# A change to a kernel

A Trainium2 kernel in raw Bass. Each change is traced through the code before it is run; then its result is given, and at the end why.

## The inputs

From the reference program:

~~~python
kernel_name = 'mk_conv_attn_hybrid_d2_conv_nchw128_r4_3943ef'
~~~

The reference program's inputs, by name, type and shape:

~~~text
x: float32 [16, 32, 16, 16]
L0_conv_weight_comp: float32 [32, 169]
L0_conv_kpe: float32 [1, 1, 51, 51]
L1_attn_Wq: float32 [32, 32]
L1_attn_bq: float32 [32]
L1_attn_Wk: float32 [32, 32]
L1_attn_bk: float32 [32]
L1_attn_Wv: float32 [32, 32]
L1_attn_bv: float32 [32]
L1_attn_Wo: float32 [32, 32]
L1_attn_bo: float32 [32]
L1_attn_Ws: float32 [32, 1]
L1_attn_bs: float32 [1]
L1_ffn_ffn_w1: float32 [33, 19, 32, 128]
L1_ffn_ffn_b1: float32 [33, 19, 128]
L1_ffn_ffn_w2: float32 [33, 19, 128, 32]
L1_ffn_ffn_b2: float32 [33, 19, 32]
L1_ffn_wq: float32 [33, 19, 32, 32]
L1_ffn_wk: float32 [33, 19, 32, 32]
L1_ffn_wv: float32 [33, 19, 32, 32]
L1_ffn_wo: float32 [33, 19, 32, 32]
L1_ffn_attn_mask: bool [33, 19]
L1_ffn_ffn_mask: bool [33, 19]
~~~

## The kernel

This version passes the check below. Parts that the changes do not touch are left out, as marked.

~~~python
import numpy as np
import concourse.bass as bass
from concourse import mybir
from contextlib import ExitStack
F32 = mybir.dt.float32
BF16 = mybir.dt.bfloat16
I32 = mybir.dt.int32
U32 = mybir.dt.uint32
U8 = mybir.dt.uint8
U16 = mybir.dt.uint16
ALU = mybir.AluOpType
ACT = mybir.ActivationFunctionType
AX = mybir.AxisListType
P = 128
B, C, HW = 16, 32, 16
S = HW * HW
NH = S // P
NG = B * C // P
GB = B // NG
KS = 51
R = KS // 2
YH = P // HW
# ... lines 23 to 29 left out
NOPS, NSTEPS, HID = 19, 33, 128
SCALE = float(np.float32(1.0 / np.sqrt(C)))
DECAY = float(np.exp(np.float32(-0.1)))
NEG = -1e30
# ... lines 34 to 46 left out
def constants():
    ident = np.eye(P, dtype=np.float32)
# ... lines 49 to 55 left out
    rows = np.arange(P)
# ... lines 57 to 59 left out
    rank = np.tile(NOPS - np.arange(NOPS, dtype=np.float32), (P, 1))
    c = {"constf": np.concatenate([blk.reshape(P, -1), col.reshape(P, -1), same.astype(np.float32), stepcode, rank], axis=1)}
    i = np.arange(S)[:, None]
    j = np.arange(S)[None, :]
# ... lines 64 to 71 stand in the diff
            chunk[k, q, k, q] = 1
    gather = np.repeat(chunk.transpose(1, 0, 2, 3), C, axis=0)
    c["gather"] = gather.reshape(P, NV * C)
    c["chosen"] = np.repeat(np.repeat(np.eye(NV, dtype=np.float32), GB, axis=0), C, axis=1)
# ... lines 76 to 78 left out
def build(nc, d):
    with ExitStack() as ctx:
        def sb(name, shape, dt=F32):
            return ctx.enter_context(nc.sbuf_tensor(name, shape, dt))
        def sem(name):
            return ctx.enter_context(nc.semaphore(name))
        constf = sb("constf", [P, NG * C + NG * B + P + NSTEPS + NOPS])
        ident = sb("ident", [P, P])[:, :]
# ... lines 87 to 94 left out
        stepcode = part(constf, NSTEPS)[0:NOPS, :]
# ... lines 96 to 107 stand in the diff
        xcc = sb("xcc", [P, C, NH, B])
# ... lines 109 to 124 left out
        dev = sb("dev", [P, NH * B])
# ... lines 126 to 131 stand in the diff
        sqT = sb("sqT", [P, NG, S])
# ... lines 133 to 138 left out
        hT = sb("hT", [P, NG, S])
        outT = sb("outT", [P, NG, S])
        qT = sb("qT", [P, NG, S])
        v = sb("v", [P, NH, B, C])
# ... lines 143 to 157 stand in the diff
        wl2 = sb("wl2", [C, GB * C + C + 1])
# ... lines 159 to 173 left out
        dmax = sb("dmax", [1, 1])
# ... lines 175 to 181 stand in the diff
        code = sb("code", [NOPS, NSTEPS])
# ... lines 183 to 187 left out
        top = sb("top", [1, 1])
# ... lines 189 to 204 stand in the diff
        s_gather, s_chosen, s_spread = sem("gather_loaded"), sem("chosen_loaded"), sem("spread_loaded")
        s_tabi, s_tabmove = sem("step_table_ready"), sem("step_table_moved")
        s_wA, s_wF, s_out = sem("step_attn_weights_loaded"), sem("step_ffn_weights_loaded"), sem("out_stored")
        s_dve = sem("dve_chain")
        s_zero = sem("pool_constants_written")
        s_filtD, s_filtP = sem("filter_rows_by_dve"), sem("filter_rows_by_pool")
        s_toep, s_toepA, s_toepD = sem("toeplitz_in_psum"), sem("toeplitz_copied_by_act"), sem("toeplitz_copied_by_dve")
        s_mean, s_xc, s_sq, s_vh, s_vhs, s_vp, s_std, s_rstd = (sem(n) for n in (
            "mean_in_psum", "x_centred", "x_squared", "half_vars_in_psum", "half_vars_copied", "vars_in_psum",
            "deviation_ready", "rstd_ready"))
        s_conv, s_convA, s_convD = sem("conv_in_psum"), sem("conv_scaled_by_act"), sem("conv_scaled_by_dve")
        s_lnc, s_lns, s_lnv, s_lnd, s_ln = (sem(n) for n in (
            "half_centred", "half_squared", "variance_ready", "ln_deviation_ready", "half_normed"))
        s_bd, s_bdv, s_spk, s_negm, s_vb = (sem(n) for n in (
            "block_weights_ready", "value_weights_ready", "spikes_ready", "mask_ready", "v_bias_added"))
        s_cen, s_rc, s_rq, s_rv, s_rd, s_ri1, s_ri2, s_ri3, s_rb, s_hlo, s_hhi, s_row0 = (sem(n) for n in (
            "centring_matrix_ready", "group_centred_in_psum", "group_squared", "group_variance_in_psum", "group_deviation_ready",
# ... lines 222 to 237 stand in the diff
                return
# ... lines 239 to 249 stand in the diff
        CBANK = (2, 2, 3, 3, 2, 3, 0, 1)
        CDRAIN = "AADDADAD"
        TOKENS = (4, 6)
# ... lines 253 to 256 left out
        CONVT = "DD"
# ... lines 258 to 266 stand in the diff
        K_PRE = K_WVO + 2
        K_CUR = K_PRE + NH
        K_Q = K_CUR + 1
        K_V = K_Q + 2 * NG
        K_CNT = K_V + NG
        K_RES = K_CNT + 1
        K_ATT = K_RES + NH
        STATIC = CONVT + PRE + RESY
        assert K_ATT + NG == len(STATIC)
        LATT = LPRE + ATTY
# ... lines 277 to 295 stand in the diff
                    n = count(who, self.owners[:k - RING + 1])
                    wait(pe, s_da if who == "A" else s_dd, self.a if who == "A" else self.d, n)
                elif k == 0:
                    wait(pe, s_da, self.a, 0)
                    wait(pe, s_dd, self.d, 0)
            def filled(self, eng, k):
                wait(eng, s_task, self.at, k + 1)
            def drained(self, eng, k):
                wait(eng, s_da, self.a, count("A", self.owners[:k]))
                wait(eng, s_dd, self.d, count("D", self.owners[:k]))
        st = Tasks(STATIC, y0=K_ATT)
        def rep(ap, n):
            p, m = ap.shape
            return ap.unsqueeze(1).broadcast_to([p, n, m])
        def flat(ap):
            names = "abcd"[:len(ap.shape) - 1]
            return ap.rearrange(f"p {' '.join(names)} -> p ({' '.join(names)})")
# ... lines 313 to 335 left out
        def _(sp):
            sp.dma_start(ident, d["identf"]).then_inc(s_id, 16)
            sp.dma_start(flat(wx[:, 0:1, :, :]), d["wx"][:, 0:NQ * HW]).then_inc(s_wx0, 16)
            sp.dma_start(flat(wx[:, 1:, :, :]), d["wx"][:, NQ * HW:]).then_inc(s_wx, 16)
# ... lines 340 to 344 left out
            sp.dma_start(flat(xin[:, :, :, :]).rearrange("p (h n) -> p h n", h=NH),
# ... lines 346 to 352 stand in the diff
            sp.wait_ge(s_tabi, 1)
# ... lines 354 to 358 left out
            reg_code, reg_op, reg_step, reg_kind, reg_r = (
# ... lines 360 to 386 left out
            for i in range(2):
                sp.wait_ge(s_fin, 2 * i + 1)
# ... lines 389 to 415 stand in the diff
            nc.gpsimd.memset(eps[:, :], 1e-5).then_inc(s_zero, 1)
            nc.gpsimd.memset(onesb[:, :], 1.0).then_inc(s_zero, 1)
# ... lines 418 to 429 stand in the diff
            for g in range(NG):
                wait(pool, s_da, 0, count("A", STATIC[:K_V + g + 1]))
# ... lines 432 to 446 stand in the diff
                pool.alloc_register("pool_" + n) for n in ("code", "op", "step", "kind", "round"))
            pool.reg_mov(reg_r, 1)
# ... lines 449 to 456 left out
                placed(nc.gpsimd, g).then_inc(s_ri3, 1)
# ... lines 458 to 469 stand in the diff
                pool.reg_alu(reg_kind, reg_code, 3, ALU.bitwise_and)
                b = pool.snap(reg_step, min_val=0, max_val=NSTEPS - 1)
# ... lines 472 to 479 stand in the diff
            pe.matmul(t.bank(k)[:, 0:cols], lhsT, rhs, start=True, stop=True).then_inc(s_task, 1)
        def transposed_pe(pe, k, src, h):
            st.fill_wait(pe, k)
            for g in range(NG):
                mm = pe.transpose(st.bank(k)[:, g * P:(g + 1) * P], flat(src[:, h, g * GB:(g + 1) * GB, :]), ident)
            mm.then_inc(s_task, 1)
        def strip(b):
            q = b % GB
# ... lines 488 to 572 stand in the diff
                for h in range(NH + 1):
                    if h:
                        pe.wait_ge(s_lnc, NH * n + h)
                    spare(SPAREB, SPARE)
            def spare(into, n):
                for i in range(n):
                    pe.matmul(into, ident[:, 0:P // 2].bitcast(BF16), constf[:, 0:2 * P].bitcast(BF16), start=True, stop=True)
            pe.wait_ge(s_zero, 1)
            for i in range(WARM):
                pe.matmul(bank[0][:, 0:2 * P], ones256[:, 0:P // 2].bitcast(BF16), ones256[:, :].bitcast(BF16), start=True, stop=True)
            def toeplitz(ck):
                for i in range(NT):
# ... lines 585 to 590 left out
                    if TBANK[n] in TBANK[:n]:
                        last = max(m for m in range(n) if TBANK[m] == TBANK[n])
# ... lines 593 to 665 left out
            for g in range(NG):
                mm = pe.matmul(st.bank(K_CUR)[0:B, 0:S], wsb[:, g, :], xt[:, g, :], start=(g == 0), stop=(g == NG - 1))
# ... lines 668 to 676 left out
            reg_att, reg_task, reg_da, reg_dd = (pe.alloc_register(n) for n in ("pe_att", "pe_task", "pe_da", "pe_dd"))
# ... lines 678 to 683 left out
            pe.reg_mov(reg_dd, count("D", STATIC))
            reg_code, reg_op, reg_step, reg_kind, reg_r = (
                pe.alloc_register("pe_" + n) for n in ("code", "op", "step", "kind", "round"))
            pe.reg_mov(reg_r, 1)
# ... lines 688 to 712 stand in the diff
                else:
                    pe.wait_ge(s_resD, g - 1)
                pe.matmul(bank[CENTREB[g]][:, 0:S], centre[:, :], outT[:, g, :], start=True, stop=True).then_inc(s_rc, 1)
            def variance(g):
                pe.wait_ge(s_rq, g + 1)
                for k in range(NV):
                    mm = pe.matmul(bank[VARB[g]][0:C, 0:C], gather[:, k, :], sqT[:, g, k * C:(k + 1) * C],
                                   start=(k == 0), stop=(k == NV - 1))
                mm.then_inc(s_rv, 1)
            def scale(g):
                if g == NG - 1:
                    pe.wait_ge(s_ri2, 1)
                else:
# ... lines 726 to 732 stand in the diff
            pe.reg_load(reg_op, opi[0:1, 0:1])
# ... lines 734 to 740 left out
            scale(0)
            scale(1)
            variance(2)
# ... lines 744 to 750 stand in the diff
                with pe.If(pe.snap(reg_next) != 0):
                    pe.reg_alu(reg_loads, reg_r, 16, ALU.mult)
                    loads = pe.snap(reg_loads)
                    pe.wait_ge(s_wA, loads)
                    for i in range(2):
                        pe.matmul(bank[into[i]][:, 0:P], wa[:, i * GB * C:(i + 1) * GB * C],
                                  rep(wa[:, (2 * GB + i) * C:(2 * GB + i + 1) * C], NG), start=True, stop=True).then_inc(s_wp, 1)
            weight_products(FIRSTP)
            with pe.While(lambda: pe.snap(reg_code) < NONE):
# ... lines 760 to 815 left out
                with pe.If(kind >= 2):
                    att = pe.snap(reg_att)
                    t = Tasks(LATT, pe.snap(reg_task), pe.snap(reg_da), pe.snap(reg_dd))
                    wp = pe.snap(reg_wp)
                    wait(pe, s_bd2, wp, 2)
                    pe.wait_ge(s_hlo, 2)
                    pe.wait_ge(s_hhi, 2)
                    def ahead():
# ... lines 824 to 843 stand in the diff
                    token0_row()
                    weigh_pe(pe, att, t, len(LPRE), NG - 1)
                    k = K_HF + GB + 1
                    t.drained(pe, k - 1)
                    outputs(t, k, (0, 1))
                    t.drained(pe, k)
# ... lines 850 to 855 left out
                with pe.If(kind == 2):
                    b = pe.snap(reg_step, min_val=0, max_val=NSTEPS - 1)
                    att = pe.snap(reg_att)
# ... lines 859 to 862 left out
                    pe.wait_ge(s_da, da)
                    pe.wait_ge(s_dd, dd)
# ... lines 865 to 887 stand in the diff
            def ln_act():
# ... lines 889 to 891 left out
                for h in range(NH):
                    hb = slice(h * B, (h + 1) * B)
                    act.wait_ge(s_lnv, h + 1)
                    nc.scalar.activation(dev[:, hb], var[:, hb], ACT.Sqrt, bias=eps[:, :], scale=1.0 / C).then_inc(s_lnd, 1)
# ... lines 896 to 901 left out
            def scale_conv(j):
                act.wait_ge(s_conv, j + 1)
                for cg in (2 * j, 2 * j + 1):
                    if CDRAIN[cg] == "A":
                        nc.scalar.activation(convr[:, cg, :], bank[CBANK[cg]][:, (cg % 2) * S:(cg % 2 + 1) * S], ACT.Copy,
                                             scale=rstd[:, cg:cg + 1]).then_inc(s_convA, 1)
# ... lines 908 to 946 left out
            def copy_values(t, k, g):
                t.filled(act, k)
                nc.scalar.activation(v[:, :, g * GB:(g + 1) * GB, :].rearrange("p h b c -> p h (b c)"),
                                     t.bank(k)[:, 0:S].rearrange("p (h n) -> p h n", h=NH), ACT.Copy).then_inc(s_da, 1)
# ... lines 951 to 988 left out
            with act.While(lambda: act.snap(reg_code) < NONE):
# ... lines 990 to 1021 left out
                r = act.snap(reg_r)
# ... lines 1023 to 1034 stand in the diff
                    t = Tasks(LATTF, act.snap(reg_task))
# ... lines 1036 to 1048 left out
        def _(dve):
            chain = {"base": 0, "n": 0}
            def link(ins):
                chain["n"] += 1
                ins.then_inc(s_dve, 1)
                dve.wait_ge(s_dve, chain["base"] + chain["n"])
# ... lines 1055 to 1163 left out
            with dve.If(dve.snap(reg_u) != 0):
                with dve.Fori(0, LIF_BLOCKS) as _i:
                    with dve.If(dve.snap(reg_u) != 0):
                        chain["base"], chain["n"] = dve.snap(reg_c), 0
# ... lines 1168 to 1170 left out
# ... lines 1171 to 1211 stand in the diff
# ... lines 1212 to 1214 left out
            def normed(g):
                dve.wait_ge(s_rb, g + 1)
                nc.vector.tensor_tensor(hT[:, g, :], bank[VARB[g]][:, S:2 * S], hT[:, g, :],
                                        ALU.mult).then_inc(s_hlo if g < 2 else s_hhi, 1)
# ... lines 1219 to 1227 left out
            reg_code, reg_op, reg_step, reg_kind, reg_r = (
# ... lines 1229 to 1243 left out
            reg_att, reg_task, reg_da, reg_dd = (dve.alloc_register(n) for n in ("dve_att", "dve_task", "dve_da", "dve_dd"))
            dve.reg_alu(reg_c, reg_c, chain["n"], ALU.add)
            dve.reg_mov(reg_att, B)
            reg_wp, reg_ffa, reg_ffd = (dve.alloc_register("dve_" + n) for n in ("weight_products", "ffn_act", "ffn_dve"))
            dve.reg_mov(reg_wp, 0)
            dve.reg_mov(reg_ffa, count("A", STATIC))
            dve.reg_mov(reg_ffd, count("D", STATIC))
            dve.reg_mov(reg_task, len(STATIC))
            dve.reg_mov(reg_da, count("A", STATIC))
# ... lines 1253 to 1275 stand in the diff
                    wp = dve.snap(reg_wp)
                    for i, (diagonal, scale) in enumerate(((bda, SCALE), (bdv, 1.0))):
                        dve.wait_ge(s_wp, wp + (i + 1))
                        block_diagonal(diagonal, bank[of[i]][:, 0:P], scale).then_inc(s_bd2, 1)
# ... lines 1280 to 1289 left out
            with dve.While(lambda: dve.snap(reg_code) < NONE):
# ... lines 1291 to 1338 left out
                with dve.If(kind >= 2):
                    att = dve.snap(reg_att)
                    chain["base"], chain["n"] = dve.snap(reg_c), 0
# ... lines 1342 to 1348 stand in the diff
                    b = dve.snap(reg_step, min_val=0, max_val=NSTEPS - 1)
                    chain["base"], chain["n"] = dve.snap(reg_c), 0
# ... lines 1351 to 1353 left out
                    normed_output(t, K_HF + GB, NG - 1, hT).then_inc(s_dd, 1)
# ... lines 1355 to 1377 left out
def kernel(**inputs):
# ... lines 1379 to 1385 left out
    def swapped(a):
        return _np.swapaxes(a, -1, -2)
    def tok(a):
        return a.reshape(B, C, S).transpose(2, 0, 1).reshape(S, B * C)
    def down(a):
        return _np.tile(a.reshape(1, -1), (P, 1))
    def reps(a):
        return _np.tile(a.reshape(C, -1), (GB, 1))
# ... lines 1394 to 1398 left out
    ff = {n: g["L1_ffn_" + n].reshape((steps,) + g["L1_ffn_" + n].shape[2:])
          for n in ("wq", "wk", "wv", "wo", "ffn_w1", "ffn_b1", "ffn_w2", "ffn_b2")}
    arrays = {
        "xtok": tok(g["x"]), "xrev": tok(g["x"][:, :, :, ::-1]),
        "wx": wc[:, :, columns].reshape(NCK, C8, NQ, HW, HW).transpose(3, 1, 0, 2, 4).reshape(P, NCK * NQ * HW),
        "kx": _np.repeat(kper[R - HW + 1:R + HW, R - HW + 1 + shifts].transpose(1, 0, 2), C8, axis=0).reshape(P, NB * HW),
        "wl1": _np.concatenate([reps(at["Wq"]), reps(at["Wk"]), reps(at["Ws"]), reps(at["bq"]),
# ... lines 1406 to 1413 stand in the diff
# ... lines 1414 to 1422 left out
~~~

## The check

Each version is built for the chip and then run in the instruction-level simulator with its race detector on. The run must end, and the outputs must be finite and agree with the reference within bounds. A version can fail by a data race, a semaphore race, a deadlock, NaN or inf, wrong values, a read of memory that it has not written, or a refusal by the build. The simulator fills memory that was never written with NaN and refuses most reads of bytes that still belong to an earlier tile.

## Change 1, to the kernel above

~~~diff
--- before.py
+++ after.py
@@ -64,8 +64,6 @@
     ok = ((j <= i) & (j >= i - 32)) | (j % 16 == 0) | (j < 4)
     m = np.where(ok, 0.0, NEG).astype(np.float32).reshape(NH, P, S).transpose(1, 0, 2)
     c["maskc"] = np.ascontiguousarray(m).reshape(P, NH * S)
-    mt = np.where(ok.T, 0.0, NEG).astype(np.float32).reshape(NH, P, S).transpose(1, 0, 2)
-    c["maskt"] = np.ascontiguousarray(mt).reshape(P, NH * S)
     chunk = np.zeros((NV, GB, NV, GB), np.float32)
     for k in range(NV):
         for q in range(GB):
@@ -96,12 +94,10 @@
         rank = part(constf, NOPS)[0:1, :]
         ones256 = sb("ones256", [P, P])
         onesb = sb("onesb", [B, P], BF16)
-        identb = sb("identb", [P, P], BF16)
-        onesq = sb("onesq", [P, P], BF16)
+        onesq = sb("onesq", [1, P], BF16)
         onesc = sb("onesc", [P, C])
         tiny = sb("tiny", [1, S], BF16)
         maskc = sb("maskc", [P, NH, S])
-        maskt = sb("maskt", [P, NH, S])
         eps = sb("eps", [P, 1])
         xin = sb("xin", [P, NH, B, C])
         xrev = sb("xrev", [P, NH, B, C])
@@ -126,6 +122,7 @@
         inv = sb("inv", [P, NH * B])
         table = sb("table", [1, 1])
         seen = sb("seen", [1, 1])
+        loaded = sb("loaded", [1, 1])
         xt = sb("xt", [P, NG, S])
         kt = sb("kt", [P, NG, S])
         centre = sb("centre", [P, P])
@@ -143,15 +140,12 @@
         relu = big[:, 0:GB * NG * S].rearrange("p (q g s) -> p q g s", q=GB, g=NG)
         probT = [big[:, (GB * NG + NH * i) * S:(GB * NG + NH * (i + 1)) * S].rearrange("p (h s) -> p h s", h=NH)
                  for i in range(B)]
-        halves = sb("halves", [P, B - GB, S])
+        NSH = 6
+        sh = [sb(f"shifted{i}", [P, NH, S]) for i in range(NSH)]
         nmax = sb("nmax", [P, B, NH])
-        rest = sb("rest", [P, B, NH])
-        parts = sb("parts", [P, NH, B, C], BF16)
-        mrow = sb("mrow", [P, NG, S], BF16)
         sinv = sb("sinv", [P, NG, S])
         yn = sb("yn", [P, NG, S])
         negm = sb("negm", [P, NH, S])
-        negmT = sb("negmT", [P, NH, S], BF16)
         wl1 = sb("wl1", [P, 2 * C + 5])
         wqr, wkr = wl1[:, 0:C], wl1[:, C:2 * C]
         wsr, bqr, bkr, bsr, bor = (wl1[:, 2 * C + i:2 * C + i + 1] for i in range(5))
@@ -175,7 +169,6 @@
         unsettled = sb("unsettled", [1, 1], I32)
         spk = sb("spk", [B, S], BF16)
         spm = sb("spm", [P, S])
-        spmT = sb("spmT", [P, NH])
         masks8 = sb("masks8", [NOPS, 2, NSTEPS], U8)
         maskf = sb("maskf", [NOPS, 2, NSTEPS])
         anyf = sb("anyf", [NOPS, NSTEPS])
@@ -189,16 +182,15 @@
         hit = sb("hit", [1, NOPS])
         opi = sb("opi", [1, 1], I32)
         NWA = 2 * GB * C + 2 * C
-        wa = sb("wa", [C, NWA + HID])
-        wf = sb("wf", [HID, C + 2])
-        w1r = sb("w1r", [P, HID])
-        wfs = sb("wfs", [HID, C + 2])
+        wa = sb("wa", [C, NWA])
+        wf = sb("wf", [P, C + 2 + HID])
+        wfs = sb("wfs", [P, C + 2 + HID])
+        w1r = wfs[:, C + 2:]
         h0 = sb("h0", [HID, 1])
         w2s, b1s, b2s = wfs[:, 0:C], wfs[:, C:C + 1], wfs[:, C + 1:C + 2]
         tabd = nc.dram_tensor("step_table", [NOPS, NSTEPS + 1], I32)
         psum = ctx.enter_context(nc.psum_tensor("bank", [P, 8 * 512], F32))
         bank = [psum[:, i * 512:(i + 1) * 512] for i in range(8)]
-        s_maskt = sem("transposed_mask_loaded")
         s_xrev, s_xin, s_id, s_cf, s_mask, s_wx0, s_wx, s_kx, s_wl1, s_wl2, s_tabl = (sem(n) for n in (
             "reversed_x_loaded", "x_loaded", "identity_loaded", "constf_loaded", "mask_loaded", "first_filter_weights_loaded", "filter_weights_loaded", "kpe_loaded",
             "attn_weights_loaded", "attn_value_weights_loaded", "step_masks_loaded"))
@@ -222,16 +214,14 @@
             "group_deviation_inverted", "last_group_scale_placed", "group_scale_placed", "group_scale_in_psum",
             "first_groups_normed", "last_groups_normed", "first_token0_in_psum"))
         s_task, s_da, s_dd = sem("task_in_psum"), sem("task_drained_by_act"), sem("task_drained_by_dve")
-        s_S, s_nm, s_hi, s_mid, s_part, s_M, s_mr, s_T, s_P, s_ps = (sem(n) for n in (
-            "scores_in_psum", "row_max_ready", "max_high_parts", "max_middle_parts", "max_parts_ready", "max_rows_in_psum",
-            "max_rows_copied", "shifted_scores_in_psum", "exponentials_ready", "halves_added"))
-        s_negmT, s_resP, s_resD, s_idb = (sem(n) for n in (
-            "transposed_mask_ready", "residual_added_by_pool", "residual_added_by_dve", "bf16_identity_ready"))
+        s_S, s_nm, s_cp, s_sh, s_T, s_P = (sem(n) for n in (
+            "scores_in_psum", "row_max_ready", "scores_copied", "scores_shifted", "shiftedT_in_psum", "exponentials_ready"))
+        s_resP, s_resD = sem("residual_added_by_pool"), sem("residual_added_by_dve")
         s_w1z, s_row, s_op, s_seen, s_wp, s_bd2 = sem("ffn_weights_placed"), sem("token0_in_psum"), sem("op_ready"), sem("op_seen_by_pool"), sem(
             "step_weight_products_in_psum"), sem("step_block_weights_ready")
         s_h0, s_h0r, s_rowc = sem("token0_hidden_in_psum"), sem("token0_hidden_ready"), sem("token0_copied")
         s_fin = sem("out_ready")
-        s_w1p = sem("first_ffn_rows_placed")
+        s_seen2 = sem("loads_seen_by_pool")
         block = ctx.enter_context(nc.Block())
         def wait(eng, s, base, k):
             if type(base) is int and base + k <= 0:
@@ -239,11 +229,7 @@
             eng.wait_ge(s, base + k)
         RING = 2
         NPAIR = B // 2
-        LAG = 3
-        FIRST = 2 * LAG
-        SBANK = [b if b < FIRST else b % 3 for b in range(B)]
-        TBANKS = [3 + b % 3 for b in range(B)]
-        YBANK, MBANK = 6, 7
+        YBANKS = (6, 7)
         NT = NE // 4
         TBANK = [(0, 1, 5, 7, 6)[n % 5] for n in range(3 * NT)] + [(0, 1, 5, 7)[n % 4] for n in range(NT)]
         STATS = 4
@@ -258,9 +244,9 @@
         PRE = "A" + "A" + "AD" + "A" + "AAAA" + "AAAA" + "AAAA" + "D" + "AA"
         ATTY = "DDDD"
         RESY = "DDDD"
-        CENTREB = (1, 4, 7, 6)
-        VARB = (0, 2, 5, 3)
-        LPRE = "AAAA" + "AAAA"
+        CENTREB = (1, 2, 3, 6)
+        VARB = (0, 4, 5, 7)
+        LPRE = "AAAA" + "ADAD"
         FF = "ADAD" + "ADAD" + "AAAD"
         K_CONVT = 0
         K_WVO = K_CONVT + len(CONVT)
@@ -277,19 +263,19 @@
         SPARE = 7
         LATTF = LPRE + ATTY[:NG - 1] + "ADAD" + ATTY[-1] + "AA" + "ADAD" + "AD"
         K_HF = len(LPRE) + NG - 1
-        HBANK = ((0, 1, 2, 7), (3, 5, 6, 4))
+        HBANK = ((0, 1, 2, 3), (6, 5, 7, 4))
         TOKEN0 = bank[4]
         FIRST0 = bank[0]
-        ZBANK = (0, 1, 2, 7)
-        PBANK = (3, 5)
-        FIRSTP = (6, 7)
+        ZBANK = (0, 1, 2, 3)
+        PBANK = (4, 5)
+        FIRSTP = (1, 2)
         def count(who, owners):
             return sum(o == who for o in owners)
         class Tasks:
             def __init__(self, owners, at=0, a=0, d=0, y0=len(LPRE)):
                 self.owners, self.at, self.a, self.d, self.y0 = owners, at, a, d, y0
             def bank(self, k):
-                return bank[YBANK if k >= self.y0 else 8 - RING + k % RING]
+                return bank[YBANKS[(k - self.y0) % 2] if k >= self.y0 else 8 - RING + k % RING]
             def fill_wait(self, pe, k):
                 if k >= RING:
                     who = self.owners[k - RING]
@@ -346,7 +332,6 @@
                          d["xtok"].rearrange("(h p) n -> p h n", p=P)).then_inc(s_xin, 16)
             sp.dma_start(masks8[:, :, :], d["masks"]).then_inc(s_tabl, 16)
             sp.dma_start(flat(maskc[:, :, :]), d["maskc"]).then_inc(s_mask, 16)
-            sp.dma_start(flat(maskt[:, :, :]), d["maskt"]).then_inc(s_maskt, 16)
             sp.dma_start(flat(gather[:, :, :]), d["gather"]).then_inc(s_gather, 16)
             sp.dma_start(flat(chosen[:, :, :]), d["chosen"]).then_inc(s_chosen, 16)
             sp.dma_start(spread[:, :], d["spread"]).then_inc(s_spread, 16)
@@ -389,27 +374,19 @@
                 sp.dma_start(d["out"].rearrange("(g p) s -> p g s", p=P)[:, 2 * i:2 * i + 2, :],
                              outT[:, 2 * i:2 * i + 2, :]).then_inc(s_out, 16)
             sp.wait_ge(s_out, 32)
-        def attention_pool(pool, base, masked):
-            for n in range(NPAIR + 2):
-                if n < NPAIR:
-                    bs = slice(2 * n, 2 * n + 2)
-                    top2 = nmax[:, bs, :].rearrange("p b h -> p h b")
-                    rest2 = rest[:, bs, :].rearrange("p b h -> p h b")
-                    wait(pool, s_nm, base, 2 * n + 2)
-                    nc.gpsimd.tensor_copy(parts[:, :, bs, 0], top2).then_inc(s_hi, 2)
-                    wait(pool, s_hi, base, 2 * n + 2)
-                    nc.gpsimd.tensor_tensor(rest2, top2, parts[:, :, bs, 0], ALU.subtract)
-                    nc.gpsimd.tensor_tensor(parts[:, :, bs, 1], top2, parts[:, :, bs, 0], ALU.subtract).then_inc(s_mid, 2)
-                    wait(pool, s_mid, base, 2 * n + 2)
-                    nc.gpsimd.tensor_tensor(parts[:, :, bs, 2], rest2, parts[:, :, bs, 1], ALU.subtract).then_inc(s_part, 2)
-                if n >= LAG + 1:
-                    for b in (2 * (n - LAG - 1), 2 * (n - LAG - 1) + 1):
-                        if b < B - GB:
-                            wait(pool, s_P, base, b + 1)
-                            nc.gpsimd.tensor_tensor(halves[:, b, :], probT[b][:, 0, :], probT[b][:, 1, :],
-                                                    ALU.add).then_inc(s_ps, 1 if b < B - GB - 1 else 1 + GB)
-                if masked and n >= NPAIR:
-                    masked(n - NPAIR)
+        def attention_pool(pool, masked, between, reg_att=None):
+            for b in range(B):
+                if masked:
+                    pool.wait_ge(s_nm, b + 1)
+                else:
+                    att = pool.snap(reg_att) + 1
+                    pool.wait_ge(s_nm, att)
+                    pool.reg_alu(reg_att, reg_att, 1, ALU.add)
+                for ih in range(NH):
+                    last = nc.gpsimd.tensor_scalar(sh[b % NSH][:, ih, :], sh[b % NSH][:, ih, :], nmax[:, b, ih:ih + 1], 1.0,
+                                                   ALU.subtract if masked else ALU.add, ALU.mult)
+                last.then_inc(s_sh, 1)
+                between(b)
         @block.gpsimd
         def _(pool):
             nc.gpsimd.memset(ones256[:, :], 1.0 / S).then_inc(s_zero, 1)
@@ -418,12 +395,10 @@
             nc.gpsimd.memset(dsum[:, :], 0.0).then_inc(s_zero, 1)
             nc.gpsimd.memset(onesq[:, :], 1.0)
             nc.gpsimd.memset(onesc[:, :], 1.0)
-            nc.gpsimd.memset(tiny[:, :], 1e-30)
-            nc.gpsimd.memset(parts[:, :, :, :], 0.0).then_inc(s_zero, 1)
+            nc.gpsimd.memset(tiny[:, :], 1e-30).then_inc(s_zero, 1)
             for ck in (1, 2, 3):
                 filter_rows(ck, pool, nc.gpsimd.tensor_tensor, s_filtP)
             pool.wait_ge(s_id, 16)
-            nc.gpsimd.tensor_copy(identb[:, :], ident).then_inc(s_idb, 1)
             wait(pool, s_da, 0, count("A", STATIC[:K_PRE]))
             pool.wait_ge(s_cf, 16)
             nc.gpsimd.tensor_tensor(bdv[:, :], wvo[:, :], blk, ALU.mult).then_inc(s_bdv, 1)
@@ -432,15 +407,14 @@
                 for h in range(NH):
                     vg = v[:, h, g * GB:(g + 1) * GB, :]
                     nc.gpsimd.tensor_tensor(vg, vg, rep(bvo[:, :], GB), ALU.add).then_inc(s_vb, 1)
-            pool.wait_ge(s_maskt, 16)
-            wait(pool, s_dd, 0, count("D", STATIC[:K_CNT + 1]))
-            for h in range(NH):
-                nc.gpsimd.tensor_scalar(negmT[:, h, :], maskt[:, h, :], spmT[:, h:h + 1], None, ALU.add).then_inc(s_negmT, 1)
             def residual(g):
                 wait(pool, s_dd, 0, count("D", STATIC[:K_ATT + g + 1]))
                 wait(pool, s_da, 0, count("A", STATIC[:K_ATT]))
                 nc.gpsimd.tensor_tensor(outT[:, g, :], outT[:, g, :], yn[:, g, :], ALU.add).then_inc(s_resP, 1)
-            attention_pool(pool, 0, residual)
+            def residuals(b):
+                if b >= 12 and (b - 12) % 3 == 0:
+                    residual((b - 12) // 3)
+            attention_pool(pool, True, residuals)
             reg_att = pool.alloc_register("pool_att")
             pool.reg_mov(reg_att, B)
             reg_code, reg_op, reg_step, reg_kind, reg_r = (
@@ -458,12 +432,8 @@
             reg_next = pool.alloc_register("pool_next_kind")
             pool.reg_alu(reg_next, reg_code, 3, ALU.bitwise_and)
             with pool.If(pool.snap(reg_next) == 1):
-                pool.wait_ge(s_wA, 16)
                 pool.wait_ge(s_wF, 16)
                 pool.wait_ge(s_ri3, NG - 1)
-                for q in range(GB):
-                    nc.gpsimd.tensor_copy(w1r[q * C:(q + 1) * C, :], wa[:, NWA:NWA + HID]).then_inc(s_w1p, 1)
-                pool.wait_ge(s_w1p, GB)
                 nc.gpsimd.tensor_copy(wfs[:, :], wf[:, :]).then_inc(s_w1z, 1)
             with pool.While(lambda: pool.snap(reg_code) < NONE):
                 pool.reg_alu(reg_step, reg_code, 2, ALU.logical_shift_right)
@@ -472,8 +442,13 @@
                 kind = pool.snap(reg_kind)
                 nc.gpsimd.memset(seen[:, :], 0.0).then_inc(s_seen, 1)
                 with pool.If(kind >= 2):
-                    attention_pool(pool, pool.snap(reg_att), None)
-                    pool.reg_alu(reg_att, reg_att, B, ALU.add)
+                    def place_weights(b):
+                        if b == 10:
+                            r = pool.snap(reg_r)
+                            pool.wait_ge(s_wF, r * 16)
+                            nc.gpsimd.tensor_tensor(loaded[:, :], eps[0:1, :], eps[0:1, :], ALU.add).then_inc(s_seen2, 1)
+                            nc.gpsimd.tensor_copy(wfs[:, :], wf[:, :]).then_inc(s_w1z, 1)
+                    attention_pool(pool, False, place_weights, reg_att)
                 next_step(pool, b, reg_r, reg_op, reg_code)
         def product_pe(pe, t, k, lhsT, rhs, cols):
             t.fill_wait(pe, k)
@@ -488,85 +463,51 @@
             return b // GB, slice(q * C, (q + 1) * C), (q * C, 0)
         def score_pe(pe, b, h, keys):
             g, rows, at_row = strip(b)
-            mm = pe.matmul(bank[SBANK[b]][:, h * S:(h + 1) * S], qT[rows, g, h * P:(h + 1) * P], keys[rows, g, :],
+            mm = pe.matmul(bank[b % 4][:, h * S:(h + 1) * S], qT[rows, g, h * P:(h + 1) * P], keys[rows, g, :],
                            start=True, stop=True, tile_position=at_row)
             if h == NH - 1:
                 mm.then_inc(s_S, 1)
-        def shifted_pe(pe, b, h, keys):
-            g, rows, at_row = strip(b)
-            mm = pe.matmul(bank[TBANKS[b]][:, h * S:(h + 1) * S], keys[rows, g, h * P:(h + 1) * P], qT[rows, g, :],
-                           start=False, stop=(h == NH - 1), tile_position=at_row)
-            if h == NH - 1:
-                mm.then_inc(s_T, 1)
-        def max_rows_pe(pe, base, n):
-            wait(pe, s_part, base, 2 * n + 2)
-            to = slice(2 * C * (n % 2), 2 * C * (n % 2 + 1))
-            if n >= 2:
-                wait(pe, s_mr, base, 2 * n - 2)
+        def scores_pe(pe, bs, keys):
             for h in range(NH):
-                mm = pe.matmul(bank[MBANK][to, h * P:(h + 1) * P], flat(parts[:, h, 2 * n:2 * n + 2, :]), identb[:, :],
-                               start=True, stop=True, tile_position=(0, 2 * C * (n % 2)))
-            mm.then_inc(s_M, 2)
-        def shift_pe(pe, base, n, masked):
-            wait(pe, s_mr, base, 2 * n + 2)
-            for b in (2 * n, 2 * n + 1):
-                if b >= FIRST - 3:
-                    wait(pe, s_P, base, b - 2)
-                else:
-                    wait(pe, s_nm, base, b + 4)
-                g, rows, at_row = strip(b)
-                if masked:
-                    pe.matmul(bank[TBANKS[b]][:, :], identb[:, :], flat(negmT[:, :, :]), start=True, stop=False)
-                pe.matmul(bank[TBANKS[b]][:, :].rearrange("p (h s) -> p h s", h=NH), onesq[rows, :], rep(mrow[rows, g, :], NH),
-                          start=not masked, stop=False, tile_position=at_row)
+                for b in bs:
+                    score_pe(pe, b, h, keys)
+        def turn_pe(pe, base, b):
+            wait(pe, s_sh, base, b + 1)
+            if b >= 2:
+                wait(pe, s_P, base, b - 1)
+            for jh in range(NH):
+                for ih in range(NH):
+                    mm = pe.transpose(bank[4 + b % 2][:, jh * S + ih * P:jh * S + (ih + 1) * P],
+                                      sh[b % NSH][:, ih, jh * P:(jh + 1) * P], ident)
+            mm.then_inc(s_T, 1)
         def weigh_pe(pe, base, t, k0, g):
-            t.drained(pe, k0 + g)
+            t.drained(pe, k0 + max(g - 1, 0))
             if t is st and g == 0:
                 pe.wait_ge(s_vb, NG * NH)
             wait(pe, s_P, base, GB * (g + 1))
-            out = bank[YBANK]
+            out = bank[YBANKS[g % 2]]
             for jh in range(NH):
                 for q in range(GB):
                     b = g * GB + q
                     pe.matmul(out[q * C:(q + 1) * C, 0:S], v[:, jh, b, :], probT[b][:, jh, :],
                               start=(jh == 0), stop=(jh == NH - 1), tile_position=(0, q * C))
             if t is st:
-                pe.matmul(out[:, S:2 * S], onesq[0:1, :], tiny[:, :], start=True, stop=False)
-            if g < NG - 1:
-                wait(pe, s_ps, base, GB * (g + 1) if g < NG - 2 else B)
+                pe.matmul(out[:, S:2 * S], onesq[:, :], tiny[:, :], start=True, stop=False)
+            for jh in range(NH):
                 for q in range(GB):
-                    mm = pe.matmul(out[q * C:(q + 1) * C, S:2 * S], onesc[:, :], halves[:, g * GB + q, :],
-                                   start=t is not st, stop=True, tile_position=(0, q * C))
-            else:
-                for jh in range(NH):
-                    for q in range(GB):
-                        mm = pe.matmul(out[q * C:(q + 1) * C, S:2 * S], onesc[:, :], probT[g * GB + q][:, jh, :],
-                                       start=t is not st and jh == 0, stop=(jh == NH - 1), tile_position=(0, q * C))
+                    mm = pe.matmul(out[q * C:(q + 1) * C, S:2 * S], onesc[:, :], probT[g * GB + q][:, jh, :],
+                                   start=t is not st and jh == 0, stop=(jh == NH - 1), tile_position=(0, q * C))
             mm.then_inc(s_task, 1)
-        def first_scores_pe(pe, bs, keys):
-            for h in range(NH):
-                for b in bs:
-                    score_pe(pe, b, h, keys)
-        def attention_pe(pe, base, t, k0, keys, ahead, masked=None):
+        def attention_pe(pe, base, t, k0, keys, ahead, masked):
             ahead()
-            t.drained(pe, k0)
-            max_rows_pe(pe, base, 0)
-            for n in range(LAG, NPAIR + LAG):
-                if n - LAG + 1 < NPAIR:
-                    max_rows_pe(pe, base, n - LAG + 1)
-                shift_pe(pe, base, n - LAG, masked)
-                if n < NPAIR:
-                    wait(pe, s_nm, base, 2 * n - 1 if n > LAG else 2)
-                for h in range(NH):
-                    for i in range(2):
-                        if n < NPAIR:
-                            score_pe(pe, 2 * n + i, h, keys)
-                    for i in range(2):
-                        shifted_pe(pe, 2 * (n - LAG) + i, h, keys)
-                if n >= LAG + 2 and n % 2 == 1 and n < NPAIR + LAG - 1:
-                    weigh_pe(pe, base, t, k0, (n - LAG - 2) // 2)
-                if masked and n == NPAIR + 1:
-                    masked()
+            for n in range(B // 2):
+                if n + 2 < B // 2:
+                    wait(pe, s_nm if masked else s_cp, base, 2 * n + 2)
+                    scores_pe(pe, (2 * n + 4, 2 * n + 5), keys)
+                turn_pe(pe, base, 2 * n)
+                if n % 2 == 0 and n:
+                    weigh_pe(pe, base, t, k0, n // 2 - 1)
+                turn_pe(pe, base, 2 * n + 1)
         @block.tensor
         def _(pe):
             def keep_clock(n):
@@ -688,25 +629,20 @@
             reg_next, reg_loads = pe.alloc_register("pe_next_kind"), pe.alloc_register("pe_attn_loads")
             pe.wait_ge(s_tabmove, 32)
             def before_spikes():
-                first_scores_pe(pe, (0, 1, 2, 3), kt)
+                scores_pe(pe, (0, 1, 2, 3), kt)
                 pe.wait_ge(s_spk, 1)
                 st.fill_wait(pe, K_CNT)
-                pe.matmul(st.bank(K_CNT)[:, 0:S], onesb[:, :], spk[:, :], start=True, stop=True)
-                for h in range(NH):
-                    mm = pe.matmul(st.bank(K_CNT)[:, S + h:S + h + 1], spk[:, h * P:(h + 1) * P], onesb[:, 0:1], start=True, stop=True)
-                mm.then_inc(s_task, 1)
+                pe.matmul(st.bank(K_CNT)[:, 0:S], onesb[:, :], spk[:, :], start=True, stop=True).then_inc(s_task, 1)
                 for h in range(NH):
                     transposed_pe(pe, K_RES + h, tok, h)
                 spare(bank[5], 6)
-                first_scores_pe(pe, (4, 5), kt)
-                pe.wait_ge(s_idb, 1)
-                pe.wait_ge(s_negmT, NH)
             def first_token0():
                 pe.wait_ge(s_resP, 1)
                 pe.wait_ge(s_cen, 1)
                 pe.wait_ge(s_nm, B)
                 pe.matmul(FIRST0[0:1, C:2 * C], outT[:, 0, 0:1], centre[:, 0:C], start=True, stop=True).then_inc(s_row0, 1)
-            attention_pe(pe, 0, st, K_ATT, kt, before_spikes, first_token0)
+            attention_pe(pe, 0, st, K_ATT, kt, before_spikes, True)
+            first_token0()
             def centred(g):
                 if g < 2:
                     pe.wait_ge(s_resP, g + 1)
@@ -726,7 +662,6 @@
                     pe.wait_ge(s_ri3, g + 1)
                 pe.matmul(bank[VARB[g]][:, S:2 * S], spread[:, :], invs[:, g, :], start=True, stop=True).then_inc(s_rb, 1)
             centred(0)
-            pe.wait_ge(s_P, B - 2)
             centred(1)
             weigh_pe(pe, 0, st, K_ATT, NG - 1)
             pe.wait_ge(s_op, 1)
@@ -744,7 +679,7 @@
             centred(3)
             scale(2)
             variance(3)
-            spare(TOKEN0, 4)
+            spare(bank[1], 4)
             scale(3)
             def weight_products(into=PBANK):
                 pe.reg_alu(reg_next, reg_code, 2, ALU.bitwise_and)
@@ -824,20 +759,18 @@
                         product_pe(pe, t, 0, bda[:, :], hT[:, 0, :], S)
                         product_pe(pe, t, 1, bda[:, :], hT[:, 1, :], S)
                         t.drained(pe, 1)
-                        first_scores_pe(pe, (0, 1, 2, 3), hT)
+                        scores_pe(pe, (0, 1, 2, 3), hT)
                         product_pe(pe, t, 2, bda[:, :], hT[:, 2, :], S)
                         product_pe(pe, t, 3, bda[:, :], hT[:, 3, :], S)
-                        t.drained(pe, 2)
-                        first_scores_pe(pe, (4, 5), hT)
                         for g in range(NG):
                             values(t, NG + g, hT, g, bdv[:, :])
-                    attention_pe(pe, att, t, len(LPRE), hT, ahead)
+                    attention_pe(pe, att, t, len(LPRE), hT, ahead, False)
                 with pe.If(kind == 3):
                     b = pe.snap(reg_step, min_val=0, max_val=NSTEPS - 1)
                     t = Tasks(LATTF, pe.snap(reg_task), pe.snap(reg_da), pe.snap(reg_dd))
                     att = pe.snap(reg_att)
                     pe.wait_ge(s_w1z, r)
-                    wait(pe, s_P, att, B - 2)
+                    wait(pe, s_P, att, B - 1)
                     t.drained(pe, K_HF - 1)
                     token0(r)
                     hidden(r, 0)
@@ -865,23 +798,29 @@
                     pe.matmul(TOKEN0[0:1, C:2 * C], hT[:, 0, 0:1], ident[:, 0:C], start=True, stop=True).then_inc(s_row, 1)
                     next_step(pe, b, reg_r, reg_op, reg_code)
                     weight_products()
-        def attention_act(act, base, masked):
+        def attention_act(act, base, masked, meanwhile=()):
             if masked:
                 for h in range(NH):
                     st.filled(act, K_RES + h)
                     nc.scalar.activation(outT[:, :, h * P:(h + 1) * P], st.bank(K_RES + h)[:, :].rearrange("p (g s) -> p g s", g=NG),
                                          ACT.Identity, bias=bor).then_inc(s_da, 1)
-            def copy_rows(n):
-                wait(act, s_M, base, 2 * n + 2)
-                to = slice(2 * C * (n % 2), 2 * C * (n % 2 + 1))
-                nc.scalar.activation(mrow[to, n // 2, :], bank[MBANK][to, 0:S], ACT.Copy).then_inc(s_mr, 2)
-            copy_rows(0)
-            for n in range(NPAIR):
-                if n + 1 < NPAIR:
-                    copy_rows(n + 1)
-                for b in (2 * n, 2 * n + 1):
-                    wait(act, s_T, base, b + 1)
-                    nc.scalar.activation(flat(probT[b]), bank[TBANKS[b]][:, :], ACT.Exp).then_inc(s_P, 1)
+            def copy_scores(b):
+                wait(act, s_S, base, b + 1)
+                if b >= NSH:
+                    wait(act, s_T, base, b - NSH + 1)
+                nc.scalar.activation(flat(sh[b % NSH]), bank[b % 4][:, :], ACT.Copy).then_inc(s_cp, 1)
+            if not masked:
+                for b in range(4):
+                    copy_scores(b)
+                    if b < len(meanwhile):
+                        meanwhile[b]()
+                for m in meanwhile[4:]:
+                    m()
+            for b in range(B):
+                if not masked and b + 4 < B:
+                    copy_scores(b + 4)
+                wait(act, s_T, base, b + 1)
+                nc.scalar.activation(flat(probT[b]), bank[4 + b % 2][:, :], ACT.Exp, scale=-1.0 if masked else 1.0).then_inc(s_P, 1)
         @block.scalar
         def _(act):
             act.dma_start(flat(kx[:, :, :]), d["kx"]).then_inc(s_kx, 16)
@@ -1023,12 +962,13 @@
                 with act.If(kind >= 2):
                     att = act.snap(reg_att)
                     t = Tasks(LATT, act.snap(reg_task))
-                    for g in range(NG):
+                    def queries(g):
                         t.filled(act, g)
                         nc.scalar.activation(qT[:, g, :], t.bank(g)[:, 0:S], ACT.Copy).then_inc(s_da, 1)
-                    for g in range(NG):
-                        copy_values(t, NG + g, g)
-                    attention_act(act, att, False)
+                    queries(0)
+                    queries(1)
+                    attention_act(act, att, False, (lambda: queries(2), lambda: queries(3),
+                                                    lambda: copy_values(t, NG, 0), lambda: copy_values(t, NG + 2, 2)))
                     act.reg_alu(reg_att, reg_att, B, ALU.add)
                 with act.If(kind == 3):
                     b = act.snap(reg_step, min_val=0, max_val=NSTEPS - 1)
@@ -1171,41 +1111,42 @@
             chain["base"], chain["n"] = dve.snap(reg_c), 0
             nc.vector.tensor_scalar(spk[:, :], mem[:, :], 1.0, None, ALU.is_ge).then_inc(s_spk, 1)
             st.filled(dve, K_CNT)
-            nc.vector.tensor_scalar(spmT[:, :], st.bank(K_CNT)[:, S:S + NH], 0.5, NEG, ALU.is_lt, ALU.mult)
             nc.vector.tensor_scalar(spm[:, :], st.bank(K_CNT)[:, 0:S], 0.5, NEG, ALU.is_lt, ALU.mult).then_inc(s_dd, 1)
             dve.wait_ge(s_mask, 16)
             wait(dve, s_dd, 0, count("D", STATIC[:K_CNT + 1]))
             nc.vector.tensor_tensor(negm[:, :, :], maskc[:, :, :], rep(spm[:, :], NH), ALU.add).then_inc(s_negm, 1)
             dve.wait_ge(s_negm, 1)
             def row_max(base, b, masked):
-                wait(dve, s_S, base, b + 1)
-                scores = bank[SBANK[b]]
                 if masked:
+                    scores = bank[b % 4]
+                    wait(dve, s_S, base, b + 1)
+                    if b >= NSH:
+                        wait(dve, s_T, base, b - NSH + 1)
                     for ih in range(NH):
-                        m = nc.vector.tensor_tensor_reduce(probT[b][:, ih, :], scores[:, ih * S:(ih + 1) * S],
+                        m = nc.vector.tensor_tensor_reduce(sh[b % NSH][:, ih, :], scores[:, ih * S:(ih + 1) * S],
                                                            negm[:, ih, :], -1.0, -FLOOR, ALU.add, ALU.min, nmax[:, b, ih:ih + 1])
                 else:
-                    m = nc.vector.tensor_reduce(nmax[:, b, :], scores.rearrange("p (h j) -> p h j", h=NH),
-                                                AX.X, ALU.max, negate=True)
+                    wait(dve, s_cp, base, b + 1)
+                    m = nc.vector.tensor_reduce(nmax[:, b, :], sh[b % NSH][:, :, :], AX.X, ALU.max, negate=True)
                 m.then_inc(s_nm, 1)
             def normed_output(t, k, g, to):
                 t.filled(dve, k)
-                link(nc.vector.reciprocal(sinv[:, g, :], bank[YBANK][:, S:2 * S]))
-                return nc.vector.tensor_tensor(to[:, g, :], bank[YBANK][:, 0:S], sinv[:, g, :], ALU.mult)
+                link(nc.vector.reciprocal(sinv[:, g, :], bank[YBANKS[g % 2]][:, S:2 * S]))
+                return nc.vector.tensor_tensor(to[:, g, :], bank[YBANKS[g % 2]][:, 0:S], sinv[:, g, :], ALU.mult)
             def masked_output(g):
                 normed_output(st, K_ATT + g, g, yn).then_inc(s_dd, 1)
                 if g >= 2:
                     wait(dve, s_dd, 0, count("D", STATIC[:K_ATT + g + 1]))
                     wait(dve, s_da, 0, count("A", STATIC[:K_ATT]))
                     nc.vector.tensor_tensor(outT[:, g, :], outT[:, g, :], yn[:, g, :], ALU.add).then_inc(s_resD, 1)
-            def attention_dve(base, masked, output, late=None):
+            def attention_dve(base, masked, output, early=()):
                 for b in range(B):
                     row_max(base, b, masked)
-                    if b == B - 3:
-                        output(0)
-                    if late and b >= B - 2 - GB and b < B - 2:
-                        late(b - (B - 2 - GB))
-                output(1)
+                    if b == 3:
+                        for e in early:
+                            e()
+                    if b in (10, 14):
+                        output((b - 10) // GB)
             def inverted(g):
                 dve.wait_ge(s_rd, g + 1)
                 nc.vector.reciprocal(invg[:, g, :], devg[:, g, :]).then_inc(s_ri1, 1)
@@ -1253,23 +1194,15 @@
             dve.reg_mov(reg_dd, count("D", STATIC))
             dve.reg_mov(reg_r, 1)
             reg_next = dve.alloc_register("dve_next_kind")
-            def place_weights(q, r):
-                rows = slice(q * C, (q + 1) * C)
-                if q == 0:
-                    ffa, ffd = dve.snap(reg_ffa), dve.snap(reg_ffd)
-                    dve.wait_ge(s_da, ffa)
-                    dve.wait_ge(s_dd, ffd)
-                    dve.wait_ge(s_wA, r * 16)
-                    dve.wait_ge(s_wF, r * 16)
-                nc.vector.tensor_copy(w1r[rows, :], wa[:, NWA:NWA + HID])
-                if q == GB - 1:
-                    nc.vector.tensor_copy(wfs[:, :], wf[:, :]).then_inc(s_w1z, 1)
             def place_next():
                 dve.reg_alu(reg_next, reg_code, 3, ALU.bitwise_and)
                 with dve.If(dve.snap(reg_next) == 1):
                     r = dve.snap(reg_r)
-                    for q in range(GB):
-                        place_weights(q, r)
+                    ffa, ffd = dve.snap(reg_ffa), dve.snap(reg_ffd)
+                    dve.wait_ge(s_da, ffa)
+                    dve.wait_ge(s_dd, ffd)
+                    dve.wait_ge(s_wF, r * 16)
+                    nc.vector.tensor_copy(wfs[:, :], wf[:, :]).then_inc(s_w1z, 1)
             def weight_diagonals(of=PBANK):
                 dve.reg_alu(reg_next, reg_code, 2, ALU.bitwise_and)
                 with dve.If(dve.snap(reg_next) != 0):
@@ -1342,7 +1275,11 @@
                     t = Tasks(LATT, dve.snap(reg_task))
                     def output(g):
                         normed_output(t, len(LPRE) + g, g, hT).then_inc(s_dd, 1)
-                    attention_dve(att, False, output, lambda q: place_weights(q, r))
+                    def copy_values(g):
+                        t.filled(dve, NG + g)
+                        nc.vector.tensor_copy(v[:, :, g * GB:(g + 1) * GB, :].rearrange("p h b c -> p h (b c)"),
+                                              t.bank(NG + g)[:, 0:S].rearrange("p (h n) -> p h n", h=NH)).then_inc(s_dd, 1)
+                    attention_dve(att, False, output, (lambda: copy_values(1), lambda: copy_values(3)))
                     output(2)
                     dve.reg_alu(reg_c, reg_c, chain["n"], ALU.add)
                 with dve.If(kind == 3):
@@ -1406,8 +1343,9 @@
                                 reps(at["bk"]), down(at["bs"]), reps(at["bo"])], axis=1),
         "wl2": _np.concatenate([_np.tile(at["Wv"].T, (1, GB)), at["Wo"], at["bv"].reshape(C, 1)], axis=1),
         "wa": _np.concatenate([_np.tile(swapped(ff["wq"]), (1, 1, GB)), _np.tile(swapped(ff["wv"]), (1, 1, GB)),
-                               swapped(ff["wk"]), ff["wo"], ff["ffn_w1"]], axis=2),
-        "wf": _np.concatenate([ff["ffn_w2"], ff["ffn_b1"][:, :, None], _np.tile(ff["ffn_b2"], (1, GB))[:, :, None]], axis=2),
+                               swapped(ff["wk"]), ff["wo"]], axis=2),
+        "wf": _np.concatenate([ff["ffn_w2"], ff["ffn_b1"][:, :, None], _np.tile(ff["ffn_b2"], (1, GB))[:, :, None],
+                               _np.tile(ff["ffn_w1"], (1, GB, 1))], axis=2),
         "masks": _np.stack([g["L1_ffn_attn_mask"].T[:, ::-1], g["L1_ffn_ffn_mask"].T[:, ::-1]], axis=1),
     }
     arrays.update(consts)
~~~

### Trace

1. Hunks in diff order.
- Constants: `maskt` and its array go.
- Buffers: `onesq` shrinks to [1, P]; `identb`, `maskt`, `halves`, `rest`, `parts`, `mrow`, `negmT`, `spmT` go; `loaded` and six `sh` tiles [P, NH, S] arrive; `wa` loses the FFN columns, `wf`/`wfs` become [P, C+2+HID], and `w1r` becomes a view of `wfs`.
- Semaphores: the max-part family, `s_ps`, `s_negmT`, `s_idb`, `s_maskt`, `s_w1p` go; `s_cp`, `s_sh`, `s_seen2` arrive.
- Banks: scores `b % 4`, transposes `4 + b % 2`, outputs `YBANKS = (6, 7)`; new `CENTREB`, `VARB`, `HBANK`, `ZBANK`, `PBANK`, `FIRSTP`; `LPRE` becomes "AAAA"+"ADAD".
- Pool: `attention_pool` subtracts or adds `nmax` into `sh`, with residuals or the `wfs` copy between.
- PE: `turn_pe` transposes `sh`; `weigh_pe` sums `probT` directly; `attention_pe` is rewritten.
- ACT: `copy_scores` for the unmasked form, and the exponential loop.
- DVE: `row_max`, output placement, value copies, `place_next`.
- Host: `wa` and `wf` layouts.

2. Masked arithmetic. DVE's `tensor_tensor_reduce(sh..., scores, negm, -1.0, -FLOOR, ALU.add, ALU.min, nmax)` yields the negated masked score and its minimum. Pool does `ALU.subtract` of `nmax`, giving max − s, and ACT uses `scale=-1.0`, giving exp(s − max). The NEG entries are about 1e30 or 2e30, finite, and their exponentials are 0. The unmasked form has `negate=True`, Pool `ALU.add` and scale 1.0, also exp(s − max). Both signs agree.

3. Is the transposed layout right? `turn_pe` writes `bank[4 + b % 2][:, jh*S + ih*P ...]` from `sh[:, ih, jh*P:(jh+1)*P]`. For jh=1, ih=0, keys 128–255 land on partitions and queries 0–127 in columns 256–383. `probT[b][:, jh, :]` wants exactly that. Each transpose is complete in itself, so bit clearing in the shared bank loses no partial sum.

4. Masked rings, base 0. Scores 4 and 5 go to banks 0 and 1 after `s_nm >= 2`; at n=3, scores 10 and 11 after `s_nm >= 8`; at n=5, scores 14 and 15 after `s_nm >= 12`. Each count is that of the bank's last reader. `sh[0]` is rewritten by DVE at b=6 after `s_T >= 1`, and at b=15 `sh[3]` after `s_T >= 10`, the transpose of b=9. Bank 4 at b=2 waits `s_P >= 1`; at b=15 bank 5 waits `s_P >= 14`. Pool reads after `s_nm`, PE after `s_sh`. These rings hold.

5. Masked output banks 6 and 7 coincide with the task ring. `weigh_pe` for g=0 and g=1 waits `drained(k0)`, covering all earlier tasks; g=2 waits output 0, g=3 output 1. DVE issues outputs 0 and 1 after b=10 and b=14. PE has issued scores 14 and 15 by n=5, before g=2 is weighed at n=6, so no cycle arises. Pool's `residual(0)` after b=12 and `residual(1)` after b=15 need outputs already reachable. The masked attention can finish.

6. FFN weights. `np.tile(ffn_w1, (1, GB, 1))` gives 128 rows by HID, and `wf` is C+1+1+HID columns wide, matching `wfs` and `w1r`. Pool's b=10 copy follows `s_nm` of this round; PE passed product 3 of hT before the later scores, so the earlier FFN was finished. `s_w1z` still gets one increment per attention round. `s_seen2` is only incremented, and `loaded` reads `eps`, written by Pool's memset. The SP side of the `wf` reload is left out.

7. Tail banks. `centred(0)` uses bank 1 and `centred(1)` bank 2; `first_token0` already waited `s_nm >= 16`. `VARB[1]=4` is reached after `weigh_pe(..., NG - 1)` waited `s_P >= 16`. Bank 7 for `VARB[3]` follows `centred(3)`, whose `s_resD >= 2` comes after DVE read output 3. Closed by those waits.

8. The new counters against their bases. After the masked attention the semaphores stand at: `s_S` 16, `s_nm` 16, `s_sh` 16, `s_T` 16, `s_P` 16. What is `s_cp`? Its only increment is in `copy_scores`: `nc.scalar.activation(flat(sh[b % NSH]), ...).then_inc(s_cp, 1)`. Both calls stand under `if not masked`. So `s_cp` is 0 there. The name is new, so untouched left-out lines cannot increment it.

9. First round with `kind >= 2`. DVE has `dve.reg_mov(reg_att, B)`, and `att = dve.snap(reg_att)` is 16. `row_max` executes `wait(dve, s_cp, base, b + 1)`; for b=0 this is `s_cp >= 17`. ACT runs `copy_scores` for b=0..3, whose `s_S` waits of 17 to 20 are met by the first four scores, and `s_cp` becomes 4. ACT then attempts `copy_scores(4)`, needing `s_S >= 21`.

10. Can PE supply that score? In `attention_pe` at n=0, `wait(pe, s_nm if masked else s_cp, base, 2 * n + 2)` has the same attention-count base, 16 once the masked pass is counted, so it asks for `s_cp >= 18` before scores 4 and 5. PE stands at 18, DVE at 17, ACT at `s_S >= 21`, and Pool at `s_nm >= 17`. The value stays 4. Even all 16 copies of the round would leave 16, under the first DVE wait. The possibility that another engine tops it up is excluded by step 8.

11. Reachability and ranking. The wait is met whenever the chosen op has a step of kind 2 or 3. The step codes are computed from inputs not printed, but the kernel has dedicated paths for those kinds. Had only kind 1 occurred, the stall would not appear. No earlier certain fault was found in the masked pass. The forecast is a hang in the first unmasked attention, because its copy counter is compared with a base that includes sixteen masked items never counted on it.

Verdict before the run: it deadlocks (chance of passing: 6 in 100).

### Result

The version deadlocked.

~~~text
DeadlockException: Deadlock detected!
simulate(): machine quiescent with 16 timeline(s) still parked — deadlock:
  Core 0: ACT waits for PE, PE waits for DVE, DVE waits for ACT.
  The program has branches, so an instruction said to be still to come may never run.
  Core 0: ACT is stuck at I-2052 (Activation, kernel.py:811): scores_in_psum (Sem162) is 20 and must be >= 21. PE I-1291 (Matmult, kernel.py:466) adds 1 on each pass of its loop, and PE is stuck in that loop at I-1319; 15 more instructions would add to it.
  Core 0: PE is stuck at I-1319 (Matmult, kernel.py:595): task_drained_by_dve (Sem161) is 13 and must be >= 14. DVE I-2748 (TensorScalarPtr, kernel.py:1239) adds 1 on each pass of its loop, and DVE is stuck in that loop at I-2871; 16 more instructions would add to it.
  Core 0: DVE is stuck at I-2871 (TensorReduce, kernel.py:1130): scores_copied (Sem164) is 4 and must be >= 17. ACT I-2020 (Activation, kernel.py:811) adds 1 on 
~~~

## Trying a fix

Steps 8 to 10 found this: `scores_copied` is 4 where DVE, with attention base 16, asks for 17. The message corrects step 10 on one point: PE is parked at task_drained_by_dve 13 of 14, before its own `s_cp` wait, since DVE drains value task 5 only after four row maxima.

~~~diff
--- before.py
+++ after.py
@@ -499,9 +499,9 @@
                                    start=t is not st and jh == 0, stop=(jh == NH - 1), tile_position=(0, q * C))
             mm.then_inc(s_task, 1)
-        def attention_pe(pe, base, t, k0, keys, ahead, masked):
+        def attention_pe(pe, base, t, k0, keys, ahead, masked, copied=0):
             ahead()
             for n in range(B // 2):
                 if n + 2 < B // 2:
-                    wait(pe, s_nm if masked else s_cp, base, 2 * n + 2)
+                    wait(pe, s_nm if masked else s_cp, base if masked else copied, 2 * n + 2)
                     scores_pe(pe, (2 * n + 4, 2 * n + 5), keys)
                 turn_pe(pe, base, 2 * n)
@@ -628,4 +628,6 @@
             pe.reg_mov(reg_r, 1)
             reg_next, reg_loads = pe.alloc_register("pe_next_kind"), pe.alloc_register("pe_attn_loads")
+            reg_copied = pe.alloc_register("pe_copied")
+            pe.reg_mov(reg_copied, 0)
             pe.wait_ge(s_tabmove, 32)
             def before_spikes():
@@ -765,5 +767,6 @@
                         for g in range(NG):
                             values(t, NG + g, hT, g, bdv[:, :])
-                    attention_pe(pe, att, t, len(LPRE), hT, ahead, False)
+                    attention_pe(pe, att, t, len(LPRE), hT, ahead, False, pe.snap(reg_copied))
+                    pe.reg_alu(reg_copied, reg_copied, B, ALU.add)
                 with pe.If(kind == 3):
                     b = pe.snap(reg_step, min_val=0, max_val=NSTEPS - 1)
@@ -1117,5 +1120,5 @@
             nc.vector.tensor_tensor(negm[:, :, :], maskc[:, :, :], rep(spm[:, :], NH), ALU.add).then_inc(s_negm, 1)
             dve.wait_ge(s_negm, 1)
-            def row_max(base, b, masked):
+            def row_max(base, b, masked, copied):
                 if masked:
                     scores = bank[b % 4]
@@ -1127,5 +1130,5 @@
                                                            negm[:, ih, :], -1.0, -FLOOR, ALU.add, ALU.min, nmax[:, b, ih:ih + 1])
                 else:
-                    wait(dve, s_cp, base, b + 1)
+                    wait(dve, s_cp, copied, b + 1)
                     m = nc.vector.tensor_reduce(nmax[:, b, :], sh[b % NSH][:, :, :], AX.X, ALU.max, negate=True)
                 m.then_inc(s_nm, 1)
@@ -1140,7 +1143,7 @@
                     wait(dve, s_da, 0, count("A", STATIC[:K_ATT]))
                     nc.vector.tensor_tensor(outT[:, g, :], outT[:, g, :], yn[:, g, :], ALU.add).then_inc(s_resD, 1)
-            def attention_dve(base, masked, output, early=()):
+            def attention_dve(base, masked, output, early=(), copied=0):
                 for b in range(B):
-                    row_max(base, b, masked)
+                    row_max(base, b, masked, copied)
                     if b == 3:
                         for e in early:
@@ -1195,4 +1198,6 @@
             dve.reg_mov(reg_r, 1)
             reg_next = dve.alloc_register("dve_next_kind")
+            reg_copied = dve.alloc_register("dve_copied")
+            dve.reg_mov(reg_copied, 0)
             def place_next():
                 dve.reg_alu(reg_next, reg_code, 3, ALU.bitwise_and)
@@ -1280,5 +1285,6 @@
                         nc.vector.tensor_copy(v[:, :, g * GB:(g + 1) * GB, :].rearrange("p h b c -> p h (b c)"),
                                               t.bank(NG + g)[:, 0:S].rearrange("p (h n) -> p h n", h=NH)).then_inc(s_dd, 1)
-                    attention_dve(att, False, output, (lambda: copy_values(1), lambda: copy_values(3)))
+                    attention_dve(att, False, output, (lambda: copy_values(1), lambda: copy_values(3)), dve.snap(reg_copied))
+                    dve.reg_alu(reg_copied, reg_copied, B, ALU.add)
                     output(2)
                     dve.reg_alu(reg_c, reg_c, chain["n"], ALU.add)
~~~

Both consumers now count copies from 0 and add 16 per unmasked attention, matching ACT. DVE reaches its fourth maximum, drains task 5 and releases PE; each `s_cp` wait then has its copies ahead. One more register per engine is a small risk. A larger one is a second fault in code that had never run, such as a bank reuse. Chance of passing: 72 in 100.

The patched version passed the check.

The run confirms that counting copies from 0 lets the kernel finish (the patched version was not run on a chip). It cures the fault and gives up nothing of the change: the same copies are waited for, at one register each on PE and DVE. That PE was parked at value task 7, waiting for task 5, rests on left-out lines and is likely. The pass does not show how many unmasked attentions ran, so the two additions of `B` are not proven singly.

## Why change 1 failed

A wait's `base` plus `k` may count only increments made on that same semaphore. That comes from how `wait` adds `base` and `k`. Before the change the unmasked pass waited on `s_S` in `row_max` and on `s_nm` in `attention_pe`. Both passes increment these, so the attention base fitted.

By the code a chip would hang in the same way, since the count cannot be reached (not run).

The trace in hindsight. The forecast was right, and steps 8 and 9 decided it.

Step 10 is false in "PE stands at 18". PE was still waiting for a DVE drain, likely inside `ahead()`, and had not come to the `s_cp` wait of `attention_pe`. The trace missed the link through DVE's `early` value copies. The wait for 18 exists and could not have been met.

The first result settles step 11's doubt about reachability, and the pass of the patched version shows no further fault behind this one in the check. Step 7 on `VARB[1]` leaned on left-out lines for the place of `variance(1)`.

To carry over. When a change adds a semaphore that only one branch increments, check each wait's base against the increments made on that semaphore, especially where the base was initialised to count work done by the other branch.
